# A change to a kernel

A Trainium2 kernel in raw Bass. Each change is traced through the code before it is run; then its result is given, and at the end why.

## The inputs

From the reference program:

~~~python
kernel_name = 'mk_gnn_ffn_d4_gnn_r32_e10b88'
~~~

The reference program's inputs, by name, type and shape:

~~~text
x: float32 [3125, 256]
src: int32 [53125]
dst: int32 [53125]
edge_attr_8: float32 [53125, 8]
edge_weight: float32 [53125]
L0_gnn_W: float32 [4, 256, 64]
L0_gnn_a_src: float32 [4, 64, 1]
L0_gnn_a_dst: float32 [4, 64, 1]
L0_ffn_router_w: float32 [8, 256]
L0_ffn_w1: float32 [8, 256, 256]
L0_ffn_b1: float32 [8, 256]
L0_ffn_w2: float32 [8, 256, 256]
L0_ffn_b2: float32 [8, 256]
L1_gnn_W_rel: float32 [256, 256]
L1_gnn_b_rel: float32 [256]
L1_gnn_W_root: float32 [256, 256]
L1_gnn_gamma: float32 [256]
L1_gnn_beta: float32 [256]
L1_ffn_W1: float32 [256, 1024]
L1_ffn_b1: float32 [1024]
L1_ffn_Wg: float32 [1024, 8]
L1_ffn_bg: float32 [8]
L1_ffn_Wd: float32 [8, 1024, 256]
L1_ffn_bd: float32 [8, 256]
L2_gnn_W1: float32 [256, 256]
L2_gnn_as1: float32 [256]
L2_gnn_ad1: float32 [256]
L2_gnn_b1: float32 [256]
L2_gnn_W2: float32 [256, 256]
L2_gnn_as2: float32 [256]
L2_gnn_ad2: float32 [256]
L2_gnn_b2: float32 [256]
L2_gnn_W3: float32 [256, 256]
L2_gnn_as3: float32 [256]
L2_gnn_ad3: float32 [256]
L2_gnn_b3: float32 [256]
L2_ffn_Wr: float32 [256, 8]
L2_ffn_br: float32 [8]
L2_ffn_ln_g: float32 [8, 256]
L2_ffn_ln_b: float32 [8, 256]
L2_ffn_W1: float32 [8, 256, 1024]
L2_ffn_b1: float32 [8, 1024]
L2_ffn_W2: float32 [8, 1024, 256]
L2_ffn_b2: float32 [8, 256]
L3_gnn_c1_w1: float32 [256, 256]
L3_gnn_c1_b1: float32 [256]
L3_gnn_c1_w2: float32 [256, 256]
L3_gnn_c1_b2: float32 [256]
L3_gnn_c1_g: float32 [256]
L3_gnn_c1_b: float32 [256]
L3_gnn_bn1_g: float32 [256]
L3_gnn_bn1_b: float32 [256]
L3_gnn_c2_w1: float32 [256, 256]
L3_gnn_c2_b1: float32 [256]
L3_gnn_c2_w2: float32 [256, 256]
L3_gnn_c2_b2: float32 [256]
L3_gnn_c2_g: float32 [256]
L3_gnn_c2_b: float32 [256]
L3_gnn_bn2_g: float32 [256]
L3_gnn_bn2_b: float32 [256]
L3_ffn_Wr: float32 [256, 8]
L3_ffn_br: float32 [8]
L3_ffn_W1: float32 [8, 256, 512]
L3_ffn_b1: float32 [8, 512]
L3_ffn_W2: float32 [8, 512, 256]
L3_ffn_b2: float32 [8, 256]
L3_ffn_gamma: float32 [256]
L3_ffn_beta: float32 [256]
~~~

## The kernel

This version passes the check below. Parts that the changes do not touch are left out, as marked.

~~~python
from contextlib import ExitStack
import concourse.bass as bass
from concourse import mybir
F32 = mybir.dt.float32
BF16 = mybir.dt.bfloat16
I32 = mybir.dt.int32
I16 = mybir.dt.int16
U16 = mybir.dt.uint16
ALU = mybir.AluOpType
ACT = mybir.ActivationFunctionType
AX_X = mybir.AxisListType.X
RMAX = bass.bass_isa.ReduceOp.max
PE, DVE, ACTIVATION = mybir.EngineType.PE, mybir.EngineType.DVE, mybir.EngineType.Activation
N, E, C = 3125, 53125, 256
P = 125
T = N // P
CH = E // P
KH = C // 128
GT = 5
NG = T // GT
GN = GT * P
PARTS = ((0, 3), (3, 2))
BLK = 20
TB = 5
GD = TB * BLK
GROUPS = -(-N // GD)
# ... lines 27 to 34 left out
BIG = 1.0e30
SPAN = 448
SPANS = tuple((a, min(a + SPAN, N)) for a in range(0, N, SPAN))
# ... lines 38 to 42 left out
class Phase:
    count = 0
# ... lines 45 to 58 left out
    def sb(self, name, shape, dt=F32):
        return self.stack.enter_context(self.nc.sbuf_tensor(self.tag + name, shape, dt))
    def psum(self, name, shape, dt=F32):
        return self.stack.enter_context(self.nc.psum_tensor(self.tag + name, shape, dt))
    def sem(self, name):
        self.sems.append(self.nc.alloc_semaphore(self.tag + name))
        return self.sems[-1]
    def block(self):
        return self.stack.enter_context(self.nc.Block())
class Steps:
    def __init__(self, eng, sem, base=0):
        self.eng, self.sem, self.base, self.n = eng, sem, base, 0
    def __call__(self, ins):
        self.n += 1
        ins.then_inc(self.sem, 1)
        self.eng.wait_ge(self.sem, self.base + self.n)
def tile(t):
    return bass.ds(t, 1)
def nodes(t, n=1):
    return bass.ds(t * P, n * P)
def rows(ap):
    return ap.rearrange("(t p) c -> p t c", p=P)
class Graph:
    def __init__(self, nc, stack):
        def sb(name, shape, dt=F32):
            return stack.enter_context(nc.sbuf_tensor(name, shape, dt))
# ... lines 85 to 87 left out
        self.weight = sb("edge_weight_col", [P, CH + PAD])
        self.iota = sb("node_number", [P, N + WIN], I16)
        self.ident = sb("identity", [128, 128])
        self.zeros = sb("zeros", [P, C + 2 * HEADS])
        self.ones = sb("ones", [128, P])
# ... lines 93 to 97 left out
        before = nc.s_assert_within(values[TB], 0, CH * BLOCKS)
# ... lines 99 to 112 left out
        count = eng.value_load(self.windows[0:1, 1, tile(r)], min_val=1, max_val=most)
        before = eng.value_load(self.windows[0:1, 2, tile(r)], min_val=0, max_val=most * ROUNDS)
# ... lines 115 to 136 left out
        ends = ph.sb("ends", [P, 2, CH])
# ... lines 138 to 142 left out
        both = ph.sb("both", [1, 2, 2, BLOCKS // 2])
        q = ph.sb("q", [1, 5, BLOCKS])
        qi = ph.sb("qi", [1, BLOCKS], I32)
        before = ph.sb("before", [1, BLOCKS], I32)
        round_ends = ph.sb("round_ends", [1, 2, ROUNDS])
        turned = ph.psum("turned", [1, 2, 2, 256])
        cleared = ph.sem("cleared")
# ... lines 150 to 153 left out
        step = ph.sem("step")
        ends_ready = ph.sem("ends_ready")
        joined = ph.sem("joined")
        reached = ph.sem("reached")
# ... lines 158 to 276 left out
    then(dve.scalar_tensor_tensor(out=var[:], in0=diff[:], scalar=0.25, in1=var[:], op0=ALU.mult, op1=ALU.add))
# ... lines 278 to 282 left out
def normalize(nc, g, X, XT, XN=None, unit_rows=False, twice=False, table=None):
# ... lines 284 to 294 left out
        turned = ph.psum("turned", [128, GT, 512])
        stat = ph.sem("stat")
        step = ph.sem("step")
# ... lines 298 to 302 left out
        stored = ph.sem("stored")
# ... lines 304 to 375 left out
def project(nc, g, XT, weight, out, bias=None, relu=False, table=None, fold=(), att=None):
# ... lines 377 to 381 left out
        vec = ph.sb("vec", [128, max(len(fold), 1), width])
        prod = ph.sb("prod", [128, width])
        b_all = ph.sb("b_all", [P, width])
        slot = ph.sb("slot", [128, GT, KH, P])
        acc = ph.psum("acc", [P, GT, 512])
        loaded = ph.sem("loaded")
        folded = ph.sem("folded")
# ... lines 389 to 392 left out
        stored = ph.sem("stored")
# ... lines 394 to 420 left out
            def feed(i, k):
                dve.tensor_copy(slot[:, k], XT[:, :, nodes(i * GT + k)]).then_inc(slot_ready, 1)
# ... lines 423 to 472 left out
def aggregate(nc, g, weights, M, AT):
    with Phase(nc) as ph:
        heavy = ph.sb("heavy", [ROWS, 4, T, GD])
        acc = ph.psum("acc", [128, 2, KH, 512])
# ... lines 477 to 485 left out
        def _(sp):
            def one(r, i, m):
                sp.wait_ge(added, r * KH + KH)
                for n in range(2):
                    slot = 2 * m + n
                    sp.dma_start(heavy[:, slot].rearrange("p h d -> p (h d)"), weights[bass.ds((r * 2 + n) * ROWS, ROWS), :]).then_inc(loaded[slot], 16)
# ... lines 492 to 496 left out
            def one(r, i, m):
                for n in range(2):
                    pe.wait_ge(loaded[2 * m + n], i * 16 + 16)
                for h in range(KH):
                    pe.wait_ge(kept, r * KH + h + 1)
                    for t in range(T):
                        last = pe.matmul(acc[:, m, h, 0:2 * GD], M[:, t, h * 128:(h + 1) * 128], heavy[0:P, 2 * m:2 * m + 2, t],
                                         start=(t == 0), stop=(t == T - 1))
                    last.then_inc(added, 1)
            over_pairs(pe, one)
        @block.scalar
        def _(act):
            def one(r, i, m):
                for h in range(KH):
                    act.wait_ge(added, (r + 2) * KH + h + 1)
                    act.activation(AT[:, h, bass.ds(r * (2 * GD), 2 * GD)], acc[:, m, h, 0:2 * GD], ACT.Copy).then_inc(kept, 1)
# ... lines 513 to 519 stand in the diff
        hi_i = ph.sb("hi_i", [P, CH + PAD], I32)
        hi = ph.sb("hi", [P, CH + PAD])
        lo = ph.sb("lo", [P, CH + PAD])
# ... lines 523 to 528 left out
        low = ph.sb("low", [P, 2, LEAD, P], BF16)
        low_more = ph.sb("low_more", [P, 2, P], BF16)
        heavy = ph.sb("heavy", [P, 2, PARTS_OF, LEAD, P], BF16)
        heavy_more = ph.sb("heavy_more", [P, 2, PARTS_OF, P], BF16)
        cell = ph.sb("cell", [P, 2, LEAD, BLK * T], BF16)
# ... lines 534 to 540 stand in the diff
        setup = ph.sem("setup")
        ready = ph.sem("ready")
        low_ready = ph.sem("low_ready")
# ... lines 544 to 547 left out
        block_kept = ph.sem("block_kept")
        flip_ready = ph.sem("flip_ready")
        flip_kept = ph.sem("flip_kept")
# ... lines 551 to 565 stand in the diff
            then(dve.tensor_copy(hi_i[:], scaled[:]))
            then(dve.tensor_scalar(hi_i[:], hi_i[:], 19, None, ALU.arith_shift_right))
            then(dve.tensor_copy(hi[:], hi_i[:]))
# ... lines 569 to 579 left out
            dve.sem_inc(block_kept, 2)
            dve.sem_inc(flip_kept, 4)
            def cells(out, b, c):
                dve.tensor_scalar(out, g.iota[:, 0:BLK * T], base[:, tile(b)], key[:, chunk_at(nc, c)], ALU.add, ALU.is_equal).then_inc(ready, 1)
            with dve.Fori(0, GROUPS) as j:
                for s, (first, rounds, before) in enumerate(g.blocks_of(nc, DVE, j)):
# ... lines 586 to 588 left out
                    dve.tensor_tensor(low[:, mine].rearrange("p a k n -> p (a k) n"), g.iota[:, 0:P].unsqueeze(1).to_broadcast([P, LEAD, P]),
                                      lo[:, chunk_at(nc, first, LEAD)].unsqueeze(2).to_broadcast([P, LEAD, P]), ALU.is_equal).then_inc(low_ready, 1)
# ... lines 591 to 605 left out
        def _(pe):
# ... lines 607 to 612 left out
            def loops(at, block_of):
                first = block_of * BLK
                for t in sorted({first // P, (first + BLK - 1) // P}):
                    lo, hi = max(first, t * P), min(first + BLK, t * P + P, LOOPED)
# ... lines 617 to 645 left out
            def turns(j):
                pe.wait_ge(block_kept, (j + 1) * TB + 2)
                for f, (a, e) in enumerate(FLIPS):
                    pe.wait_ge(flip_kept, j * len(FLIPS) + f + 1)
# ... lines 650 to 652 left out
            def step(j, looped=None):
# ... lines 654 to 662 left out
            for j in range(looped - 1):
                step(j, j + 1)
            with pe.Fori(looped - 1, GROUPS - 1) as j:
                step(j)
# ... lines 667 to 675 stand in the diff
                    for out, h in ((turned, 0), (sums[0:P, m], 1)):
                        last = act.activation(out[:, :, s * BLK:s * BLK + BLK].rearrange("p h d -> p d h"),
                                              acc[:, turn_of(nc, b), h, 0:BLK * T].rearrange("p a (d h) -> p (a d) h", h=T), ACT.Copy)
                    last.then_inc(block_kept, 1)
            def lays(j):
# ... lines 681 to 687 stand in the diff
                keeps(i * 2 + 1, i, 1)
                lays(i * 2 + 1)
# ... lines 690 to 694 left out
        def _(sp):
            sp.sem_inc(stored, 16)
            for m in range(2):
                sp.sem_inc(sums_stored[m], 16)
            with sp.Fori(0, GROUPS // 2) as i:
                for m in range(2):
                    j = i * 2 + m
# ... lines 702 to 711 stand in the diff
PIECES = ((0, 5), (5, 4), (9, 4), (13, 4))
def attend_edges(nc, g, table, a_dst, dst_flat, dst_row, X):
    W = C + HEADS
# ... lines 715 to 717 left out
    with Phase(nc) as ph:
# ... lines 719 to 726 left out
        index = ph.sb("index", [128, SETS, R_CH], I32)
# ... lines 728 to 730 left out
        spread = ph.sb("spread", [P, R_CH, P])
# ... lines 732 to 734 left out
        peak = ph.sb("peak", [P, SETS])
        minus = ph.sb("minus", [P, SETS])
        peak_of = ph.sb("peak_of", [P, T])
        factor = ph.sb("factor", [P, SETS, T])
        total = ph.sb("total", [P, T, W])
        den = ph.sb("den", [P, T, HEADS])
        acc = ph.psum("acc", [P, 2, 512])
# ... lines 742 to 748 left out
        step = ph.sem("step")
# ... lines 750 to 759 left out
        turned = ph.sem("turned")
# ... lines 761 to 763 left out
        raised = ph.sem("raised")
# ... lines 765 to 791 left out
            def one(r, m):
                pool.wait_ge(index_ready, r + 1)
                ended = pool.value_load(g.tiles[0:1, tile(r - 2), 2:3].rearrange("p r k -> p (r k)"), min_val=1, max_val=T * ROUNDS)
                for s, (lo, n) in enumerate(PIECES):
                    pool.wait_ge(spread_used, ended * NP + s + 1)
                    pool.nop(nofuse=True)
                    rows_of(r, m, lo, n)
# ... lines 799 to 812 left out
            def one(r, i, m):
                sp.wait_ge(ends_done, r + 1)
                sp.dma_start(dst_all[:, m], dst_row[bass.ds(r * GE, GE)].partition_broadcast(128)).then_inc(dst_loaded[m], 16)
# ... lines 816 to 834 left out
            def exponents(r, m):
                act.wait_ge(logit_ready, r + 1)
                act.activation(message[0:P, m, :, C:W], logit[:], ACT.Exp, bias=minus[:, m:m + 1]).then_inc(raised, 1)
            def one(r, i, m, coming):
                if coming > 0:
                    exponents(r + 1, (m + 1) % SETS)
                act.wait_ge(group_added, r + 1)
                act.activation(factor[:, m], peak_of[:], ACT.Exp, bias=minus[:, m:m + 1]).then_inc(factor_ready, 1)
                if coming >= SETS:
                    act.wait_ge(landed[m], (i + 1) * (16 * R_CH))
                    act.nop(nofuse=True)
                    indices(r + SETS, m)
                    ends_of(r + SETS, m, i + 1)
# ... lines 848 to 881 left out
            def spreads(r, t, v):
                for s, (lo, n) in enumerate(PIECES):
                    dve.wait_ge(spread_used, v * NP + s + 1)
                    dve.tensor_tensor(spread[:, lo:lo + n], g.iota[:, nodes(t)].unsqueeze(1).to_broadcast([P, n, P]),
                                      g.dstf[:, bass.ds(r * R_CH + lo, n)].unsqueeze(2).to_broadcast([P, n, P]),
                                      ALU.is_equal).then_inc(spread_ready, 1)
# ... lines 888 to 911 left out
            def one(r, i, m, coming):
                if coming > 0:
                    logits(r + 1, i + (m + 1) // SETS, (m + 1) % SETS, 0)
                    scales(r + 1, (m + 1) % SETS)
                (first, count, before), (first_next, _, _) = g.tiles_of(nc, DVE, r, 2)
                with dve.Fori(0, count) as q:
                    t = tile_at(nc, first, q)
                    v = before + q
                    after, t_after = visit_after(nc, r, q, first, count, first_next)
                    spreads(after, t_after, v + 1)
                    dve.wait_ge(factor_ready, r + 2)
                    dve.wait_ge(spread_used, v * NP + 2 * NP)
                    dve.tensor_tensor(peak_of[:, tile(t)], peak_of[:, tile(t)], peak[:, m:m + 1], ALU.max).then_inc(visit_added, 1)
                    o = total[:, tile(t), :].rearrange("p a c -> p (a c)")
                    dve.scalar_tensor_tensor(out=o, in0=o, scalar=factor[:, m, tile(t)], in1=acc[:, turn_of(nc, v), 0:W].rearrange("p a c -> p (a c)"),
                                             op0=ALU.mult, op1=ALU.add).then_inc(visit_added, 1)
                    dve.wait_ge(visit_added, v * 2 + 5)
                dve.sem_inc(group_added, 1)
# ... lines 930 to 967 left out
            def one(r, i, m, coming):
                if coming > 1:
                    terms(r + 2, (m + 2) % SETS, g.tiles_of(nc, PE, r + 2)[0])
                if coming > 0:
                    peaks(r + 1)
                (first, count, before), = g.tiles_of(nc, PE, r)
                with pe.Fori(0, count) as q:
                    v = before + q
                    at = acc[:, turn_of(nc, v), 0:W].rearrange("p a c -> p (a c)")
                    pe.wait_ge(visit_added, v * 2 + 1)
                    for s, (lo, n) in enumerate(PIECES):
                        pe.wait_ge(spread_ready, v * NP + s + 1)
                        pe.wait_ge(scaled, r * NP + s + 1)
                        for k in range(lo, lo + n):
                            last = pe.matmul(at, spread[:, k], message[0:P, m, k], start=(k == 0), stop=(k == R_CH - 1))
                        last.then_inc(spread_used, 1)
# ... lines 984 to 1002 left out
def route(nc, g, logits, picks, weight, guard=None):
    K = len(picks)
# ... lines 1005 to 1009 left out
        peak = ph.sb("peak", [P, T])
        key = ph.sb("key", [P, T])
        counted = ph.sem("counted")
        step = ph.sem("step")
        shifted = ph.sem("shifted")
        raised = ph.sem("raised")
# ... lines 1016 to 1049 left out
def place(nc, g, picks, owner, dest, plan):
    K = len(picks)
    KT = K * T
    MORE = N // UN
    UM = units_most(K)
    with Phase(nc) as ph:
        both = ph.sb("both", [P, T, NX])
# ... lines 1057 to 1064 left out
        shift = ph.sb("shift", [P, 1])
        row = ph.sb("row", [P, KT])
        begin_i = ph.sb("begin_i", [P, UM + 1], I32)
        begin = ph.sb("begin", [P, UM + 1])
# ... lines 1069 to 1080 left out
        taken = ph.sb("taken", [128, UM])
        whole = ph.sb("whole", [128, UM])
# ... lines 1083 to 1085 left out
        acc = ph.psum("acc", [P, 2, 512])
# ... lines 1087 to 1090 left out
        step = ph.sem("step")
# ... lines 1092 to 1193 left out
def split_rows(eng, out, in_, sem):
    eng.dma_start(out[0:WIDE], in_[0:WIDE]).then_inc(sem, 16)
    eng.dma_start(out[WIDE:P], in_[WIDE:P]).then_inc(sem, 16)
def collect_rows(nc, made, weight, K, X, keep=None):
# ... lines 1198 to 1205 left out
            def one(i, m):
                sp.wait_ge(used, i * (GT * K) + GT * K)
                for k in range(K):
                    split_rows(sp, got[:, m, k], made[bass.ds(wasted(K) + k * N + i * GN, GN), :].rearrange("(t p) c -> p t c", p=P), loaded[m])
# ... lines 1210 to 1243 left out
        turned = ph.psum("turned", [128, 512])
# ... lines 1245 to 1248 left out
        cleared = ph.sem("cleared")
# ... lines 1250 to 1374 left out
            def feed(v, first=False):
                dve.wait_ge(got_ready, v + unused + 1)
                if not first:
                    dve.wait_ge(unit_turned, v)
                dve.nop(nofuse=True)
                dve.tensor_copy(rows_in[:], got[0:P, slot_at(v, unused)].rearrange("p a c -> p (a c)")).then_inc(rows_ready, 1)
# ... lines 1381 to 1409 left out
def sparse_experts(nc, g, logits, XN, X, table, made, K, guard=None, keep=False, **weights):
    with ExitStack() as st:
        weight = st.enter_context(nc.sbuf_tensor(f"weight{Phase.count}", [P, T, K], F32))
        plan = st.enter_context(nc.sbuf_tensor(f"plan{Phase.count}", [P, 3, NX], I32))
# ... lines 1414 to 1420 left out
        collect_rows(nc, made, weight, K, X, keep=XN if keep else None)
def experts(nc, g, XT, share, out, w1, b1, w2, hidden, gain=None, offset=None, pairs=4, choose=None):
# ... lines 1423 to 1536 left out
        acc = ph.psum("acc", [128, 4, 512])
# ... lines 1538 to 1569 left out
def norm_over_nodes(nc, g, F, gamma, beta, relu, add=None):
# ... lines 1571 to 1574 left out
        minus = ph.sb("minus", [128, KH])
        var = ph.sb("var", [128, KH])
        root = ph.sb("root", [128, KH])
        scale = ph.sb("scale", [128, KH])
        shift = ph.sb("shift", [128, KH])
        tmp = ph.sb("tmp", [128, KH])
        loaded = ph.sem("loaded")
        step = ph.sem("step")
# ... lines 1583 to 1631 left out
        turned = ph.psum("turned", [P, GT, 512])
# ... lines 1633 to 1660 left out
def hidden_logits(nc, g, XT, w1, b1, wg, bg, logits):
    hidden = w1.shape[-1]
    HC = hidden // 128
    with Phase(nc) as ph:
# ... lines 1665 to 1678 left out
        turned = ph.sem("turned")
# ... lines 1680 to 1689 left out
        def _(pe):
            pe.wait_ge(loaded, 64)
            with pe.Fori(0, NG) as i:
# ... lines 1693 to 1705 left out
                for m, (first, count) in enumerate(PARTS):
# ... lines 1707 to 1711 left out
                    last.then_inc(turned, 1)
        @block.scalar
        def _(act):
            act.wait_ge(loaded, 64)
            with act.Fori(0, NG) as i:
                for m, (first, count) in enumerate(PARTS):
                    act.wait_ge(gate_done, i * 2)
                    for c in range(HC):
                        act.wait_ge(up_done, i * UP + m * HC + c + 1)
                        act.activation(hid[:, m, c, 0:count * P], up[:, c % 4, 0:count * P], ACT.Gelu,
                                       bias=b1s[:, c:c + 1]).then_inc(hid_ready, 1)
        @block.vector
        def _(dve):
            dve.wait_ge(loaded, 64)
            with dve.Fori(0, NG) as i:
                for m, (first, count) in enumerate(PARTS):
                    dve.wait_ge(gate_done, i * 2 + m + 1)
                    dve.wait_ge(turned, i * 2)
                    dve.tensor_scalar(gate_row[:, m, 0:count * P], gate[:, m, 0:count * P], bgs[:, 0:1], None, ALU.add).then_inc(row_ready, 1)
                for m, (first, count) in enumerate(PARTS):
# ... lines 1732 to 1933 stand in the diff
            pe.wait_ge(folded, FOLDS)
            for b, (lo, hi) in enumerate(SPANS):
# ... lines 1936 to 1966 stand in the diff
        slot = ph.sb("slot", [P, GT, C])
        raised = ph.sem("raised")
# ... lines 1969 to 1972 left out
        def _(act):
            with act.Fori(0, NG) as i:
                for k in range(GT):
                    act.wait_ge(slot_turned, i * GT + k + 1)
                    act.activation(slot[:, k], R[:, tile(i * GT + k), :].rearrange("p a c -> p (a c)"), ACT.Gelu).then_inc(raised, 1)
        if XT is not None:
            @block.tensor
            def _(pe):
                pe.sem_inc(slot_turned, GT)
                with pe.Fori(0, NG) as i:
                    for k in range(GT):
                        pe.wait_ge(raised, i * GT + k + 1)
# ... lines 1985 to 2006 left out
def route_whole(nc, g, XT, weight, bias, number, share):
    with Phase(nc) as ph:
# ... lines 2009 to 2019 left out
        peak = ph.sb("peak", [1, 1])
# ... lines 2021 to 2024 left out
        acc = ph.psum("acc", [P, 512])
        loaded = ph.sem("loaded")
        counted = ph.sem("counted")
        step = ph.sem("step")
# ... lines 2029 to 2031 left out
        raised = ph.sem("raised")
        top_ready = ph.sem("top_ready")
        spread = ph.sem("spread")
# ... lines 2035 to 2091 left out
        step = ph.sem("step")
# ... lines 2093 to 2113 left out
        minus = ph.sb("minus", [P, T])
# ... lines 2115 to 2118 left out
        step = ph.sem("step")
# ... lines 2120 to 2126 left out
        stored = ph.sem("stored")
# ... lines 2128 to 2220 left out
def build(nc, arrays, begin=0, end=8):
    d = {name: nc.dram_tensor("in_" + name, a.shape, mybir.dt.from_np(a.dtype), kind="ExternalInput").ap()
         for name, a in arrays.items()}
    result = nc.dram_tensor("out", (N, C), F32, kind="ExternalOutput").ap()
    edge_table = nc.dram_tensor("edge_table", (N, C + HEADS), F32, kind="Internal").ap()
# ... lines 2226 to 2232 stand in the diff
        XT = top.enter_context(nc.sbuf_tensor("XT", [128, KH, N], F32))
        g = Graph(nc, top)
        load_graph(nc, g, d["src"], d["dst"], d["edge_weight"], d["x"], X)
        if begin <= 0 < end:
            normalize(nc, g, X, XT)
            with ExitStack() as st:
                a_dst = st.enter_context(nc.sbuf_tensor("a_dst", [P, T, HEADS], F32))
                with ExitStack() as s2:
                    H = s2.enter_context(nc.sbuf_tensor("H", [P, T, C + 2 * HEADS], F32))
# ... lines 2242 to 2248 stand in the diff
                logits = st.enter_context(nc.sbuf_tensor("logits0", [P, T, NX], F32))
                normalize(nc, g, X, XT, XN, table=table)
                project(nc, g, XT, d["L0_ffn_router"], logits)
# ... lines 2252 to 2264 left out
        if begin <= 3 < end:
            with ExitStack() as st:
# ... lines 2267 to 2271 left out
                sparse_experts(nc, g, logits, XN, X, table, made, K=1, hidden=4 * C, w1=w1.unsqueeze(0), b1=b1.unsqueeze(1), w2=wd, b2=bd)
        if begin <= 4 < end:
            normalize(nc, g, X, XT, unit_rows=True)
# ... lines 2275 to 2281 stand in the diff
                        gelu_rows(nc, g, R, X=X)
        if begin <= 5 < end:
# ... lines 2284 to 2290 left out
        if begin <= 6 < end:
            with ExitStack() as st:
# ... lines 2293 to 2295 left out
                for n in "12":
                    c = "L3_gnn_c" + n
                    with ExitStack() as s2:
                        H = s2.enter_context(nc.sbuf_tensor("H3" + n, [P, T, C], F32))
# ... lines 2300 to 2324 left out
~~~

## The check

Each version is built for the chip and then run in the instruction-level simulator with its race detector on. The run must end, and the outputs must be finite and agree with the reference within bounds. A version can fail by a data race, a semaphore race, a deadlock, NaN or inf, wrong values, a read of memory that it has not written, or a refusal by the build. The simulator fills memory that was never written with NaN and refuses most reads of bytes that still belong to an earlier tile.

## Change 1, to the kernel above

~~~diff
--- before.py
+++ after.py
@@ -513,7 +513,7 @@
             over_pairs(act, one)
 FLIPS = tuple((a, min(a + 4, T)) for a in range(0, T, 4))
 ROWS = 128
-def count_edges(nc, g, counts, weights):
+def count_edges(nc, g, absent, turned_counts, weights):
     with Phase(nc) as ph:
         srcf = ph.sb("srcf", [P, CH + PAD])
         scaled = ph.sb("scaled", [P, CH + PAD])
@@ -534,7 +534,9 @@
         cell_more = ph.sb("cell_more", [P, 2, BLK * T], BF16)
         turned = ph.sb("turned", [P, T, GD])
         sums = ph.sb("sums", [ROWS, 2, T, GD])
-        total = ph.sb("total", [GD, N], U16)
+        total = ph.sb("total", [GD, N], BF16)
+        big = ph.sb("big", [GD, 1])
+        whole = ph.sb("whole", [128, T, GD], U16)
         acc = ph.psum("acc", [P, 2, 2, 512])
         flip = ph.psum("flip", [GD, 4, 512])
         based = ph.sem("based")
@@ -551,15 +553,26 @@
         cleared = ph.sem("cleared")
         stored = ph.sem("stored")
         sums_stored = [ph.sem(f"sums_stored{m}") for m in range(2)]
+        whole_ready = ph.sem("whole_ready")
+        whole_stored = ph.sem("whole_stored")
         block = ph.block()
         SETUP = 9 + 2 * PARTS_OF - 1
         @block.gpsimd
         def _(pool):
             pool.iota(base_i[:], pattern=[[BLK * T, BLOCKS]], base=0, channel_multiplier=0).then_inc(based, 1)
+            pool.memset(whole[:], 0.0).then_inc(whole_ready, 1)
+            pool.sem_inc(whole_stored, 16)
+            pool.wait_ge(whole_ready, 1)
+            with pool.Fori(0, GROUPS) as j:
+                pool.wait_ge(block_kept, j * TB + (TB + 2))
+                pool.wait_ge(whole_stored, j * 16 + 16)
+                pool.nop(nofuse=True)
+                pool.tensor_copy(whole[0:P], turned[:]).then_inc(whole_ready, 1)
         @block.vector
         def _(dve):
             then = Steps(dve, setup)
             dve.memset(sums[:], 0.0).then_inc(cleared, 1)
+            dve.memset(big[:], BIG).then_inc(cleared, 1)
             then(dve.tensor_copy(ident16[:], g.ident[0:P, 0:P]))
             then(dve.tensor_copy(srcf[:], g.src[0:P]))
             then(dve.tensor_scalar(scaled[:], srcf[:], 4195.0, None, ALU.mult))
@@ -667,9 +680,10 @@
             turns(GROUPS - 1)
         @block.scalar
         def _(act):
-            act.wait_ge(cleared, 1)
+            act.wait_ge(cleared, 2)
             def keeps(j, i, m):
                 act.wait_ge(sums_stored[m], i * 16 + 16)
+                act.wait_ge(whole_ready, j + 1)
                 for s in range(TB):
                     b = j * TB + s
                     act.wait_ge(block_used, b + 3)
@@ -681,7 +695,7 @@
                 act.wait_ge(stored, j * 16 + 16)
                 for f, (a, e) in enumerate(FLIPS):
                     act.wait_ge(flip_ready, j * len(FLIPS) + f + 1)
-                    act.activation(total[:, a * P:e * P], flip[:, f % 4, 0:(e - a) * P], ACT.Copy).then_inc(flip_kept, 1)
+                    act.activation(total[:, a * P:e * P], flip[:, f % 4, 0:(e - a) * P], ACT.Relu, scale=-BIG, bias=big[:, 0:1]).then_inc(flip_kept, 1)
             keeps(0, 0, 0)
             with act.Fori(0, GROUPS // 2 - 1) as i:
                 lays(i * 2)
@@ -702,10 +716,14 @@
                     sp.wait_ge(block_kept, j * TB + (TB + 2))
                     sp.dma_start(weights[bass.ds(j * ROWS, ROWS), :], sums[:, m].rearrange("p h d -> p (h d)")).then_inc(sums_stored[m], 16)
                     sp.wait_ge(flip_kept, (j + 1) * len(FLIPS) + 4)
-                    sp.dma_start(counts[bass.ds(j * GD, GD), :], total[:]).then_inc(stored, 16)
+                    sp.dma_start(absent[bass.ds(j * GD, GD), :], total[:]).then_inc(stored, 16)
+                    sp.wait_ge(whole_ready, j + 2)
+                    sp.nop(nofuse=True)
+                    sp.dma_start(turned_counts[:, bass.ds(j * GD, GD)].rearrange("(h n) d -> n h d", n=128), whole[:]).then_inc(whole_stored, 16)
             for m in range(2):
                 sp.wait_ge(sums_stored[m], 8 * GROUPS + 16)
             sp.wait_ge(stored, 16 * GROUPS + 16)
+            sp.wait_ge(whole_stored, 16 * GROUPS + 16)
 PARTS_OF = 3
 FROM = 3
 SETS = 3
@@ -1732,202 +1750,215 @@
                     dve.wait_ge(turned, i * 2 + m + 1)
                     dve.tensor_copy(logits[:, bass.ds(i * GT + first, count), :],
                                     back[:, m, 0:count * NX].rearrange("p (t e) -> p t e", e=NX)).then_inc(kept, 1)
-def attend_nodes(nc, g, counts, XT, weight, a_src, a_dst, bias, out):
-    W = 6
+SLOTS_E = 6
+PASSES = (3, 7, 11, 15, 18)
+def attend_nodes(nc, g, absent, turned_counts, XT, weight, a_src, a_dst, bias, out):
+    UNITS = NG * T
     with Phase(nc) as ph:
-        e_room = ph.sb("e_room", [128, 2, N])
-        e = e_room[0:P]
+        e = ph.sb("e", [128, SLOTS_E, GN])
+        room_e = e[:].rearrange("p k n -> p (k n)")
         taken = [0]
         def room(n):
             taken[0] += n
-            return e_room[:, 1, taken[0] - n:taken[0]]
-        w = room(KH * (C + 1)).rearrange("p (h n) -> p h n", h=KH)
+            return room_e[:, taken[0] - n:taken[0]]
+        w = room(KH * (C + 2)).rearrange("p (h n) -> p h n", h=KH)
         vec = room(2 * C).rearrange("p (a n) -> p a n", a=2)
         prod = room(C)
         col = room(KH)
         wide = room(KH * P).rearrange("p (h n) -> p h n", h=KH)
-        x_tile = room(GT * KH * P).rearrange("p (k h n) -> p k h n", k=GT, h=KH)
-        H = ph.sb("H", [P, T, C + 1])
+        x_tile = ph.sb("x_tile", [128, GT, KH, P])
+        diag = x_tile[0:P]
+        H = ph.sb("H", [P, T, C + 2])
         S = ph.sb("S", [P, N])
-        count = ph.sb("count", [P, 3, N], U16)
-        pen = ph.sb("pen", [P, N], BF16)
-        e_low = ph.sb("e_low", [P, N])
-        eT = ph.sb("eT", [P, 4, 4, P])
-        peak = ph.sb("peak", [P, 2])
-        low = ph.sb("low", [P, T])
-        minus = ph.sb("minus", [P, 2])
-        den = ph.sb("den", [P, 2])
+        pen = ph.sb("pen", [P, 2, N], BF16)
+        reached = ph.sb("reached", [P, N], BF16)
+        count = ph.sb("count", [128, SLOTS_E, GN], U16)
+        shift = ph.sb("shift", [P, 2, 2, GN])
+        s_col = ph.sb("s_col", [P, T])
+        s_low = ph.sb("s_low", [P, T])
+        d_col = ph.sb("d_col", [P, T])
+        peak = ph.sb("peak", [P, T])
+        both = ph.sb("both", [P, GT, 2])
+        den = ph.sb("den", [P, GT])
         b_all = ph.sb("b_all", [P, C])
-        turned = ph.psum("turned", [P, 4, 512])
-        acc = ph.psum("acc", [P, 2, 512])
-        count_ready = [ph.sem(f"count_ready{k}") for k in range(3)]
-        count_free = ph.sem("count_free")
+        acc = ph.psum("acc", [P, GT, 512])
+        spread = ph.psum("spread", [P, 3, 512])
         loaded = ph.sem("loaded")
+        pen_loaded = [ph.sem(f"pen_loaded{k}") for k in range(2)]
+        count_loaded = [ph.sem(f"count_loaded{k}") for k in range(SLOTS_E)]
+        step = ph.sem("step")
         folded = ph.sem("folded")
         s_done = ph.sem("s_done")
         s_kept = ph.sem("s_kept")
         x_tile_ready = ph.sem("x_tile_ready")
         projected = ph.sem("projected")
         h_kept = ph.sem("h_kept")
-        pen_made = ph.sem("pen_made")
+        columns_ready = ph.sem("columns_ready")
         masked = ph.sem("masked")
-        minus_step = ph.sem("minus_step")
+        diag_ready = ph.sem("diag_ready")
+        shift_done = ph.sem("shift_done")
+        shift_kept = ph.sem("shift_kept")
         low_ready = ph.sem("low_ready")
-        e_low_ready = ph.sem("e_low_ready")
         leaky_ready = ph.sem("leaky_ready")
+        bounded = ph.sem("bounded")
         raised = ph.sem("raised")
         weighed = ph.sem("weighed")
-        run_turned = ph.sem("run_turned")
-        run_kept = ph.sem("run_kept")
-        run_used = ph.sem("run_used")
-        den_ready = ph.sem("den_ready")
+        unit_used = ph.sem("unit_used")
         acc_free = ph.sem("acc_free")
         block = ph.block()
-        RUNS = -(-T // 4)
         FOLDS = 5 * KH
-        banks = [turned[:, b] for b in range(4)] + [acc[:, 0]]
-        def over_tiles(eng, one, begin=0):
-            with eng.Fori(begin, T // W) as i:
-                for k in range(W):
-                    one(i * W + k, i, k)
-            one(T - 1, T // W, 0)
         @block.sync
         def _(sp):
             sp.dma_start(w[:, :, 0:C], weight.rearrange("(h p) n -> p h n", p=128)).then_inc(loaded, 16)
             sp.dma_start(vec[:, 0], a_src.partition_broadcast(128)).then_inc(loaded, 16)
             sp.dma_start(vec[:, 1], a_dst.partition_broadcast(128)).then_inc(loaded, 16)
             sp.dma_start(b_all[:], bias.partition_broadcast(P)).then_inc(loaded, 16)
-            def one(t, i, k):
-                sp.wait_ge(count_free, t + 1)
-                sp.dma_start(count[:, k % 3], counts[nodes(t), :]).then_inc(count_ready[k % 3], 16)
-            over_tiles(sp, one)
+            def tile_pen(t):
+                if t < T:
+                    if t >= 2:
+                        sp.wait_ge(masked, t - 1)
+                    split_rows(sp, pen[:, t % 2], absent[nodes(t), :], pen_loaded[t % 2])
+            def unit_count(v):
+                if v < UNITS:
+                    if v >= SLOTS_E:
+                        sp.wait_ge(weighed, v - SLOTS_E + 1)
+                    q, a = divmod(v, T)
+                    sp.dma_start(count[:, v % SLOTS_E], turned_counts[a * 128:(a + 1) * 128, q * GN:(q + 1) * GN]).then_inc(count_loaded[v % SLOTS_E], 16)
+            tile_pen(0)
+            tile_pen(1)
+            for v in range(SLOTS_E):
+                unit_count(v)
+            for t in range(GT):
+                tile_pen(t + 2)
+            for q in range(NG):
+                for u in range(T):
+                    unit_count(q * T + u + SLOTS_E)
+                    if u in PASSES:
+                        tile_pen((q + 1) * GT + PASSES.index(u) + 2)
         @block.vector
         def _(dve):
-            dve.sem_inc(count_free, 3)
-            dve.sem_inc(acc_free, 2)
-            then = Steps(dve, folded)
+            then = Steps(dve, step)
+            fold = Steps(dve, folded)
             dve.wait_ge(loaded, 64)
             for h in range(KH):
-                then(dve.tensor_tensor(prod, w[:, h, 0:C], vec[:, 0], ALU.mult))
-                then(dve.tensor_reduce(col[:, h:h + 1], prod, AX_X, ALU.add))
-                then(dve.tensor_scalar(wide[:, h], g.ones[:], col[:, h:h + 1], None, ALU.mult))
-                then(dve.tensor_tensor(prod, w[:, h, 0:C], vec[:, 1], ALU.mult))
-                then(dve.tensor_reduce(w[:, h, C:C + 1], prod, AX_X, ALU.add))
-            def feed(begin, end):
-                with dve.Fori(begin, end) as i:
-                    for k in range(GT):
-                        dve.wait_ge(projected, i * GT + k + 1)
-                        dve.tensor_copy(x_tile[:, k], XT[:, :, nodes(i * GT + k)]).then_inc(x_tile_ready, 1)
-            def lows(begin, end, count):
-                dve.wait_ge(h_kept, GT + end)
-                dve.tensor_scalar(low[:, begin:end], H[:, begin:end, C], 0.2, None, ALU.mult).then_inc(low_ready, 1)
-                dve.wait_ge(low_ready, count)
-            def d_of(t):
-                return H[:, tile(t), C:C + 1].rearrange("p a c -> p (a c)")
-            def mask(t, i, k, before=None):
-                s = k % 2
-                dve.wait_ge(count_ready[k % 3], (i * 2 + k // 3 + 1) * 16)
-                dve.tensor_scalar(pen[:], count[:, k % 3], 0.0, -BIG, ALU.is_equal, ALU.mult).then_inc(pen_made, 1)
-                dve.wait_ge(pen_made, t + 1)
-                if before is not None:
-                    dve.wait_ge(run_turned, before * RUNS)
+                fold(dve.tensor_tensor(prod, w[:, h, 0:C], vec[:, 0], ALU.mult))
+                fold(dve.tensor_reduce(w[:, h, C:C + 1], prod, AX_X, ALU.add))
+                fold(dve.tensor_scalar(wide[:, h], g.ones[:], w[:, h, C:C + 1], None, ALU.mult))
+                fold(dve.tensor_tensor(prod, w[:, h, 0:C], vec[:, 1], ALU.mult))
+                fold(dve.tensor_reduce(w[:, h, C + 1:C + 2], prod, AX_X, ALU.add))
+            def feed(i):
+                for k in range(GT):
+                    dve.wait_ge(projected, i * GT + k + 1)
+                    dve.tensor_copy(x_tile[:, k], XT[:, :, (i * GT + k) * P:(i * GT + k + 1) * P]).then_inc(x_tile_ready, 1)
+            def highest(t):
+                dve.wait_ge(pen_loaded[t % 2], (t // 2 + 1) * 32)
+                dve.wait_ge(masked, t)
                 dve.nop(nofuse=True)
-                dve.tensor_tensor_reduce(out=e[:, s], in0=S[:], in1=pen[:], scale=1.0, scalar=0.0, op0=ALU.add,
-                                         op1=ALU.max, accum_out=peak[:, s:s + 1]).then_inc(masked, 1)
-                dve.wait_ge(masked, t + 1)
-                then = Steps(dve, minus_step, t * 3)
-                then(dve.tensor_scalar(peak[:, s:s + 1], peak[:, s:s + 1], d_of(t), None, ALU.add))
-                then(dve.scalar_tensor_tensor(out=peak[:, s:s + 1], in0=peak[:, s:s + 1], scalar=0.2, in1=peak[:, s:s + 1],
-                                              op0=ALU.mult, op1=ALU.max))
-                then(dve.tensor_scalar(minus[:, s:s + 1], peak[:, s:s + 1], -1.0, None, ALU.mult))
-            def leaky(t, k):
-                dve.wait_ge(e_low_ready, t + 1)
-                dve.scalar_tensor_tensor(out=e[:, k % 2], in0=e[:, k % 2], scalar=d_of(t), in1=e_low[:], op0=ALU.add, op1=ALU.max).then_inc(leaky_ready, 1)
-            def one(t, i, k, begins=True, masks=True, ends=True):
-                s = k % 2
-                if begins:
-                    leaky(t, k)
-                if masks:
-                    mask(t + 1, i, k + 1, before=t)
-                dve.wait_ge(raised, t + 1)
-                dve.tensor_tensor_reduce(out=e[:, s], in0=e[:, s], in1=count[:, k % 3], scale=1.0, scalar=0.0, op0=ALU.mult,
-                                         op1=ALU.add, accum_out=den[:, s:s + 1]).then_inc(weighed, 1)
-                dve.wait_ge(weighed, t + 1)
-                dve.tensor_scalar(den[:, s:s + 1], den[:, s:s + 1], 1e-16, None, ALU.add).then_inc(count_free, 1)
-                dve.wait_ge(count_free, t + 4)
-                dve.reciprocal(den[:, s:s + 1], den[:, s:s + 1]).then_inc(den_ready, 1)
-                if ends:
-                    end(t - 1, k - 1, through=t)
-            def end(t, k, through):
-                s = k % 2
-                dve.wait_ge(den_ready, through)
-                dve.wait_ge(run_used, through * RUNS)
-                dve.scalar_tensor_tensor(out=out[:, tile(t), :].rearrange("p a c -> p (a c)"), in0=acc[:, s, 0:C], scalar=den[:, s:s + 1],
-                                         in1=b_all[:], op0=ALU.mult, op1=ALU.add).then_inc(acc_free, 1)
-            feed(0, 2)
-            dve.wait_ge(s_kept, len(SPANS))
-            lows(0, GT, 1)
-            mask(0, 0, 0)
-            feed(2, NG - 1)
-            leaky(0, 0)
-            feed(NG - 1, NG)
-            lows(GT, T, 2)
-            for k in range(W):
-                one(k, 0, k, begins=k > 0, ends=k > 0)
-            with dve.Fori(1, T // W) as i:
-                for k in range(W):
-                    one(i * W + k, i, k)
-            one(T - 1, T // W, 0, masks=False)
-            end(T - 1, 0, through=T)
+                dve.tensor_tensor_reduce(out=reached[:], in0=S[:], in1=pen[:, t % 2], scale=1.0, scalar=0.0, op0=ALU.subtract,
+                                         op1=ALU.max, accum_out=peak[:, t:t + 1]).then_inc(masked, 1)
+            def shifts(q):
+                p, d = peak[:, q * GT:(q + 1) * GT], d_col[:, q * GT:(q + 1) * GT]
+                dve.wait_ge(masked, (q + 1) * GT)
+                then(dve.tensor_tensor(p, p, d, ALU.add))
+                then(dve.scalar_tensor_tensor(out=p, in0=p, scalar=0.2, in1=p, op0=ALU.mult, op1=ALU.max))
+                then(dve.tensor_tensor(both[:, :, 0], d, p, ALU.subtract))
+                then(dve.scalar_tensor_tensor(out=both[:, :, 1], in0=d, scalar=0.2, in1=p, op0=ALU.mult, op1=ALU.subtract))
+                if q:
+                    dve.wait_ge(shift_done, q)
+                dve.nop(nofuse=True)
+                dve.tensor_tensor(diag.rearrange("p k h n -> p (k h) n"), g.ident[0:P, 0:P].unsqueeze(1).to_broadcast([P, 2 * GT, P]),
+                                  both[:].rearrange("p k a -> p (k a)").unsqueeze(2).to_broadcast([P, 2 * GT, P]), ALU.mult).then_inc(diag_ready, 1)
+            def leaky(q, u):
+                v = q * T + u
+                dve.wait_ge(low_ready, v + 1)
+                o = e[0:P, v % SLOTS_E]
+                dve.scalar_tensor_tensor(out=o, in0=shift[:, q % 2, 0], scalar=s_col[:, u:u + 1], in1=o, op0=ALU.add, op1=ALU.max).then_inc(leaky_ready, 1)
+            def weigh(q, u):
+                v = q * T + u
+                k = v % SLOTS_E
+                dve.wait_ge(raised, v + 1)
+                dve.wait_ge(count_loaded[k], (v // SLOTS_E + 1) * 16)
+                dve.nop(nofuse=True)
+                dve.tensor_tensor(e[0:P, k], e[0:P, k], count[0:P, k], ALU.mult).then_inc(weighed, 1)
+            def end(q):
+                dve.wait_ge(unit_used, (q + 1) * T)
+                then(dve.tensor_scalar(den[:], acc[:, :, C:C + 1].rearrange("p k a -> p (k a)"), 1e-16, None, ALU.add))
+                then(dve.reciprocal(den[:], den[:]))
+                for k in range(GT):
+                    dve.scalar_tensor_tensor(out=out[:, q * GT + k], in0=acc[:, k, 0:C], scalar=den[:, k:k + 1],
+                                             in1=b_all[:], op0=ALU.mult, op1=ALU.add).then_inc(acc_free, 1)
+            for i in range(NG):
+                feed(i)
+                if i == 0:
+                    dve.wait_ge(s_kept, len(SPANS))
+                highest(i)
+            dve.wait_ge(h_kept, T + GT)
+            then(dve.tensor_copy(s_col[:], H[:, :, C]))
+            then(dve.tensor_scalar(s_low[:], s_col[:], 0.2, None, ALU.mult))
+            then(dve.tensor_copy(d_col[:], H[:, :, C + 1]))
+            dve.memset(H[:, :, C:C + 1], 1.0).then_inc(columns_ready, 1)
+            shifts(0)
+            for q in range(NG):
+                for u in range(T):
+                    leaky(q, u)
+                    if u == 1 and q:
+                        end(q - 1)
+                    if u:
+                        weigh(q, u - 1)
+                    if u in PASSES and q < NG - 1:
+                        highest((q + 1) * GT + PASSES.index(u))
+                    if u == PASSES[-1] + 1 and q < NG - 1:
+                        shifts(q + 1)
+                weigh(q, T - 1)
+            end(NG - 1)
         @block.scalar
         def _(act):
-            def spread_low(t, k):
-                act.wait_ge(masked, t + 1)
-                act.wait_ge(leaky_ready, t)
-                act.activation(e_low[:], e[:, k % 2], ACT.Identity, bias=low[:, tile(t)], scale=0.2).then_inc(e_low_ready, 1)
-            def exponents(t, k):
-                s = k % 2
-                act.wait_ge(leaky_ready, t + 1)
-                act.wait_ge(minus_step, t * 3 + 3)
-                act.activation(e[:, s], e[:, s], ACT.Exp, bias=minus[:, s:s + 1]).then_inc(raised, 1)
-            def keep(t, begin, end):
-                for r in range(begin, end):
-                    n = min(4, T - 4 * r)
-                    act.wait_ge(run_used, t * RUNS + max(r - 3, 0))
-                    act.wait_ge(run_turned, t * RUNS + r + 1)
-                    act.activation(eT[:, r % 4, 0:n], turned[:, r % 4, 0:n * P].rearrange("p (a n) -> p a n", a=n),
-                                   ACT.Copy).then_inc(run_kept, 1)
-            def one(t, k, coming=2):
-                keep(t, 0, 4)
-                if coming > 0:
-                    exponents(t + 1, k + 1)
-                keep(t, 4, RUNS - 1)
-                if coming > 1:
-                    spread_low(t + 2, k + 2)
-                keep(t, RUNS - 1, RUNS)
             for b, (lo, hi) in enumerate(SPANS):
                 act.wait_ge(s_done, b + 1)
-                act.activation(S[:, lo:hi], banks[b % GT][:, 0:hi - lo], ACT.Copy).then_inc(s_kept, 1)
+                act.activation(S[:, lo:hi], acc[:, b % GT, 0:hi - lo], ACT.Copy).then_inc(s_kept, 1)
             act.wait_ge(s_kept, len(SPANS))
             act.sem_inc(h_kept, GT)
-            def keep_h(begin, end):
-                with act.Fori(begin, end) as i:
-                    for k in range(GT):
-                        act.wait_ge(projected, (i + 1) * GT + k + 1)
-                        act.activation(H[:, tile(i * GT + k), :].rearrange("p a c -> p (a c)"), banks[k][:, 0:C + 1],
-                                       ACT.Copy).then_inc(h_kept, 1)
-            keep_h(0, NG - 2)
-            act.wait_ge(low_ready, 1)
-            spread_low(0, 0)
-            keep_h(NG - 2, NG)
-            exponents(0, 0)
-            act.wait_ge(low_ready, 2)
-            spread_low(1, 1)
-            with act.Fori(0, T // W - 1) as i:
-                for k in range(W):
-                    one(i * W + k, k)
-            for t in range(T - 1 - W, T):
-                one(t, t % W, coming=min(T - 1 - t, 2))
+            with act.Fori(0, NG) as i:
+                for k in range(GT):
+                    act.wait_ge(projected, (i + 1) * GT + k + 1)
+                    act.activation(H[:, tile(i * GT + k), :].rearrange("p a c -> p (a c)"), acc[:, k, 0:C + 2],
+                                   ACT.Copy).then_inc(h_kept, 1)
+            act.wait_ge(columns_ready, 1)
+            def keep_shift(q):
+                act.wait_ge(shift_done, q + 1)
+                for j in range(3):
+                    n = min(2, GT - 2 * j)
+                    act.activation(shift[:, q % 2, :, 2 * j * P:(2 * j + n) * P].rearrange("p a (t n) -> p a t n", t=n),
+                                   spread[:, j, 0:n * 2 * P].rearrange("p (t a n) -> p a t n", t=n, a=2), ACT.Copy).then_inc(shift_kept, 1)
+                act.wait_ge(shift_kept, 3 * (q + 1))
+            def low(q, u):
+                v = q * T + u
+                if v >= SLOTS_E:
+                    act.wait_ge(unit_used, v - SLOTS_E + 1)
+                act.activation(e[0:P, v % SLOTS_E], shift[:, q % 2, 1], ACT.Identity, bias=s_low[:, u:u + 1]).then_inc(low_ready, 1)
+            def bounds(q, u):
+                v = q * T + u
+                o = e[0:P, v % SLOTS_E]
+                act.wait_ge(leaky_ready, v + 1)
+                act.activation(o, o, ACT.Relu, scale=-1.0, bias=g.ones[0:P, 0:1]).then_inc(bounded, 1)
+            def exponents(q, u):
+                v = q * T + u
+                o = e[0:P, v % SLOTS_E]
+                act.wait_ge(bounded, v + 1)
+                act.activation(o, o, ACT.Exp, scale=-1.0, bias=g.ones[0:P, 0:1]).then_inc(raised, 1)
+            keep_shift(0)
+            low(0, 0)
+            low(0, 1)
+            for q in range(NG):
+                for u in range(T):
+                    bounds(q, u)
+                    if u < T - 2:
+                        low(q, u + 2)
+                    elif q < NG - 1:
+                        low(q + 1, u + 2 - T)
+                    exponents(q, u)
+                    if u == T - 4 and q < NG - 1:
+                        keep_shift(q + 1)
         @block.tensor
         def _(pe):
             pe.sem_inc(projected, GT)
@@ -1936,31 +1967,37 @@
                 if b >= GT:
                     pe.wait_ge(s_kept, b - GT + 1)
                 for h in range(KH):
-                    last = pe.matmul(banks[b % GT][:, 0:hi - lo], wide[:, h], XT[:, h, lo:hi], start=(h == 0), stop=(h == KH - 1))
+                    last = pe.matmul(acc[:, b % GT, 0:hi - lo], wide[:, h], XT[:, h, lo:hi], start=(h == 0), stop=(h == KH - 1))
                 last.then_inc(s_done, 1)
             with pe.Fori(0, NG) as i:
                 for k in range(GT):
                     pe.wait_ge(x_tile_ready, i * GT + k + 1)
                     pe.wait_ge(h_kept, i * GT + k + 1)
                     for h in range(KH):
-                        last = pe.matmul(banks[k][:, 0:C + 1], x_tile[:, k, h], w[:, h], start=(h == 0), stop=(h == KH - 1))
+                        last = pe.matmul(acc[:, k, 0:C + 2], x_tile[:, k, h], w[:, h], start=(h == 0), stop=(h == KH - 1))
                     last.then_inc(projected, 1)
             pe.wait_ge(h_kept, T + GT)
-            def one(t, i, k):
-                s = k % 2
-                pe.wait_ge(weighed, t + 1)
-                for r in range(RUNS):
-                    pe.wait_ge(run_kept, t * RUNS + max(r - 3, 0))
-                    for a in range(4 * r, min(4 * r + 4, T)):
-                        last = pe.transpose(turned[:, r % 4, (a % 4) * P:(a % 4 + 1) * P], e[:, s, a * P:(a + 1) * P], g.ident[0:P, 0:P])
-                    last.then_inc(run_turned, 1)
-                pe.wait_ge(acc_free, t + 1)
-                for r in range(RUNS):
-                    pe.wait_ge(run_kept, t * RUNS + r + 1)
-                    for a in range(4 * r, min(4 * r + 4, T)):
-                        last = pe.matmul(acc[:, s, 0:C], eT[:, r % 4, a % 4], H[:, a, 0:C], start=(a == 0), stop=(a == T - 1))
-                    last.then_inc(run_used, 1)
-            over_tiles(pe, one)
+            pe.wait_ge(columns_ready, 1)
+            def spreads(q):
+                pe.wait_ge(diag_ready, q + 1)
+                if q:
+                    pe.wait_ge(shift_kept, 3 * q)
+                for k in range(GT):
+                    last = pe.matmul(spread[:, k // 2, k % 2 * 2 * P:(k % 2 + 1) * 2 * P], g.ones[0:P, 0:P], diag[:, k].rearrange("p a n -> p (a n)"),
+                                     start=True, stop=True)
+                last.then_inc(shift_done, 1)
+            spreads(0)
+            for q in range(NG):
+                if q:
+                    pe.wait_ge(acc_free, q * GT)
+                for u in range(T):
+                    v = q * T + u
+                    if u == PASSES[-1] + 3 and q < NG - 1:
+                        spreads(q + 1)
+                    pe.wait_ge(weighed, v + 1)
+                    for k in range(GT):
+                        last = pe.matmul(acc[:, k, 0:C + 1], e[0:P, v % SLOTS_E, k * P:(k + 1) * P], H[:, u, 0:C + 1], start=(u == 0), stop=(u == T - 1))
+                    last.then_inc(unit_used, 1)
 def gelu_rows(nc, g, R, XT=None, X=None):
     with Phase(nc) as ph:
         turned = ph.psum("turned", [128, GT, 512])
@@ -2226,7 +2263,8 @@
     dst_row = nc.dram_tensor("dst_row", (E,), I16, kind="Internal").ap()
     table = nc.dram_tensor("node_table", (N, C), F32, kind="Internal").ap()
     made = nc.dram_tensor("made", (wasted(2) + 2 * N, C), F32, kind="Internal").ap()
-    counts = nc.dram_tensor("edge_counts", (GROUPS * GD, N), U16, kind="Internal").ap()
+    absent = nc.dram_tensor("edge_absent", (GROUPS * GD, N), BF16, kind="Internal").ap()
+    turned_counts = nc.dram_tensor("edge_counts", (T * 128, GROUPS * GD), U16, kind="Internal").ap()
     weights = nc.dram_tensor("edge_sums", (GROUPS * ROWS, T * GD), F32, kind="Internal").ap()
     with ExitStack() as top:
         X = top.enter_context(nc.sbuf_tensor("X", [P, T, C], F32))
@@ -2242,7 +2280,7 @@
                     project(nc, g, XT, d["L0_gnn_W"], H, fold=((HEADS, d["L0_gnn_a_src"]), (HEADS, d["L0_gnn_a_dst"])),
                             table=((edge_table, 0, C + HEADS),), att=a_dst)
                 attend_edges(nc, g, edge_table, a_dst, d["dst_flat"], dst_row, X)
-            count_edges(nc, g, counts, weights)
+            count_edges(nc, g, absent, turned_counts, weights)
         if begin <= 1 < end:
             with ExitStack() as st:
                 XN = st.enter_context(nc.sbuf_tensor("XN0", [P, T, C], F32))
@@ -2275,7 +2313,7 @@
             for n in "123":
                 with ExitStack() as st:
                     R = st.enter_context(nc.sbuf_tensor("R2" + n, [P, T, C], F32))
-                    attend_nodes(nc, g, counts, XT, *(d[f"L2_gnn_{name}{n}"] for name in ("W", "as", "ad", "b")), R)
+                    attend_nodes(nc, g, absent, turned_counts, XT, *(d[f"L2_gnn_{name}{n}"] for name in ("W", "as", "ad", "b")), R)
                     if n < "3":
                         gelu_rows(nc, g, R, XT=XT)
                     else:
~~~

### Trace

1. The diff, in order.
- `count_edges`: signature takes `absent, turned_counts`; `total` becomes BF16; new `big [GD,1]`, `whole [128,T,GD]` U16 (5000 B a partition); semaphores `whole_ready`, `whole_stored`; a Pool memset and copy loop; a DVE memset of `big`; ACT waits `cleared` 2 and `whole_ready`; the flip copy becomes a Relu; SP gains a store.
- `attend_nodes`: rewritten over 125 units (5 destination groups q by 25 source tiles u), with `e` and `count` rings of 6, `pen` ring of 2, `shift` ring of 2, PSUM `acc` 5 banks and `spread` 3.
- `build`: two DRAM tensors replace `counts`; the calls follow.

2. Pool loop in `count_edges`. Does the copy see a finished `turned`? It waits `block_kept` at j*5+7; DVE gave 2 and ACT 5 per group, so at j=0 seven means all five blocks. `block_kept` rides on the second activation (`sums`); the first writes `turned` earlier on the same queue, which the Trainium skill's PSUM page calls strict FIFO for ScalarE. ACT overwrites `turned` in `keeps(j)` after `whole_ready >= j+1`: the memset gives 1, copy j-1 gives j+1. At j=0 that is the memset, at j=31 copy 30. This closes the hazard.

3. `whole`: copy j waits `whole_stored` at 16j+16, which is Pool's own 16 plus j finished stores. SP's store j waits `whole_ready` j+2, hence copy j. Could Pool's 16 and SP's first 16 be confused? The first store follows copy 0, which follows Pool's 16; ordered. The final wait is 528 = 16*32+16. Pool waits for the memset before copying; rows 125–127 stay zero.

4. Can the new waits form a cycle? `keeps(j)` needs copy j-1, which needs store j-2, which needs `flip_kept` for j-2, given by `lays(j-2)`, already behind ACT. SP reaches store j only after `lays(j)`, and of SP's stores `lays(j)` waits only for store j-1 of `total`. No cycle.

5. Mask values: Relu(BIG - BIG*count) is 1e30 at 0, 0 at 1, and 0 for more. BF16 holds 1e30. `big` is covered by `cleared` 2. The store view `(h n) d -> n h d` with n=128 is [128,25,100], matching `whole`; row a*128+n of `turned_counts` is source a*125+n, and 25*128 rows by 3200 columns are all written. Whether 5 KB more fits in this phase cannot be formed, as `LEAD` and other sizes are left out.

6. Space in `attend_nodes`, bytes a partition: old about 110000 (e_room 25000, H 25700, S 12500, count 18750, pen 6250, e_low 12500, eT 8000, rest). New about 96000 (e 15000, x_tile 5000, H 25800, S 12500, pen 12500, reached 6250, count 7500, shift 10000, rest). It shrinks. PSUM is 5+3 = 8 banks.

7. Aliases. `w`, `vec`, `prod`, `col`, `wide` take 516+512+256+2+250 = 1536 of 3750 floats, so slots 0 to 2. `low(0,0)` writes slot 0 after `columns_ready`, which DVE issues after `h_kept` 30, so every projection matmul has read `w`, and S was kept before that. `diag` overlays `x_tile`, first written in `shifts(0)` after the same wait. Both are safe.

8. Setup counts. Folding makes 5 per h, 10 = `FOLDS`. S: seven spans, b=5 waits `s_kept` 1 for bank 0. `feed(i)` waits `projected` i*5+k+1 with 5 preset, so x_tile k has been consumed. DVE alternates `feed` and `highest`; `feed(1)` needs projections of group 0, which need only `h_kept` up to 5, preset by ACT after S. SP issues pens 2 to 6 as `masked` reaches 1 to 5, so `highest(0..4)` all find data. No stall.

9. Pens: two DMAs add 32 on `pen_loaded[t%2]`. Can pen t+2 feed pen t's wait? It is issued after `masked` t+1, thus after `highest(t)`. In the main loop `highest(7)` is at u=11, pen 7 is issued at SP's u=3 after `weighed` 4, which DVE gives at u=4. For q=0, u=18: pen 9 is issued at SP's u=11, after `weighed` 12. Fine. `reached` in BF16 is only a discarded output; `peak` is F32 and the accumulating op is max. Operand forms are as in the earlier `tensor_tensor_reduce`, with subtract replacing add of a negative.

10. `shifts(q)`: `both` holds d-p and 0.2d-p; PE with ones broadcasts the diagonals: k=0,1 in bank 0, 2,3 in bank 1, 4 in bank 2, 250 columns each. The second `start=True` in a bank clears bits, not data, per the Trainium skill's PSUM page, and nothing accumulates there. `keep_shift` reads after `shift_done`; the next spread waits `shift_kept` 3q. `shift[(q+1)%2]` is rewritten at ACT's u=21 of group q, after every leaky of q-1. `both` and `diag` rewriting follows `shift_done`.

11. Units. v=0: low 1, leaky 1, bounds, exp, weigh, PE. v=6: `low` waits `unit_used` 1, so PE has released slot 0; count 6 waits `weighed` 1. `count_loaded[0]` wait for v=6 is 32. For v=124: slot 4, wait 21*16; its loads are v=4,10,...,124, 21 of them. The algebra: max((s+d)-p, 0.2(s+d)-p), then exp(1-relu(1-x)) = exp(min(x,1)), so absent pairs stay finite and count 0 removes them. H column C is 1.0 after `s_col` and `d_col` handling, giving the denominator; `d_col` uses column C+1, untouched by the memset.

12. Group boundary, q=1: PE waits `acc_free` 5 before unit 25. DVE does leaky(1,0), leaky(1,1), then `end(0)`, waiting `unit_used` 25; weigh(0,24) already ran. `low(1,1)`, v=26, needs `unit_used` 21, available. PE `spreads(1)` before unit 21 needs `diag_ready` 2, from DVE at u=19. ACT's `keep_shift(1)` at u=21 needs units through 20; weigh(20) needs exponents(20), done before. exponents(21) precedes `keep_shift`, so DVE's weigh(21) is free. The last `end(4)` waits 125. No cycle, and `den` reuse is ordered through `acc_free` and PE.

13. Other uses of `counts` in the left-out lines of `build` cannot be seen; the printed calls all changed. Weighing: no fault followed to failure. The riskiest access is ACT's rewrite of `turned` beside the Pool copy, closed by `act.wait_ge(whole_ready, j + 1)`; the next is the `e` ring, closed by `act.wait_ge(unit_used, v - SLOTS_E + 1)`. A pass is expected, with space in `count_edges` the residual doubt.

Verdict before the run: it passes the check (chance of passing: 82 in 100).

### Result

The version passed the check.

## Why change 1 passed

A near version produced NaN or inf:

~~~text
NonfiniteError: dt.float32@p28_e_set:[[3125, 125], [1, 625]]_acted has 305 nonfinite elements, 0.39039999999999997%
~~~

From that version to this one:

~~~diff
--- before.py
+++ after.py
@@ -1751,5 +1751,5 @@
                     dve.tensor_copy(logits[:, bass.ds(i * GT + first, count), :],
                                     back[:, m, 0:count * NX].rearrange("p (t e) -> p t e", e=NX)).then_inc(kept, 1)
-SLOTS_E = 5
+SLOTS_E = 6
 PASSES = (3, 7, 11, 15, 18)
 def attend_nodes(nc, g, absent, turned_counts, XT, weight, a_src, a_dst, bias, out):
@@ -1801,4 +1801,5 @@
         low_ready = ph.sem("low_ready")
         leaky_ready = ph.sem("leaky_ready")
+        bounded = ph.sem("bounded")
         raised = ph.sem("raised")
         weighed = ph.sem("weighed")
@@ -1879,5 +1880,5 @@
                 dve.wait_ge(count_loaded[k], (v // SLOTS_E + 1) * 16)
                 dve.nop(nofuse=True)
-                dve.scalar_tensor_tensor(out=e[0:P, k], in0=e[0:P, k], scalar=3.0, in1=count[0:P, k], op0=ALU.min, op1=ALU.mult).then_inc(weighed, 1)
+                dve.tensor_tensor(e[0:P, k], e[0:P, k], count[0:P, k], ALU.mult).then_inc(weighed, 1)
             def end(q):
                 dve.wait_ge(unit_used, (q + 1) * T)
@@ -1936,19 +1937,26 @@
                     act.wait_ge(unit_used, v - SLOTS_E + 1)
                 act.activation(e[0:P, v % SLOTS_E], shift[:, q % 2, 1], ACT.Identity, bias=s_low[:, u:u + 1]).then_inc(low_ready, 1)
+            def bounds(q, u):
+                v = q * T + u
+                o = e[0:P, v % SLOTS_E]
+                act.wait_ge(leaky_ready, v + 1)
+                act.activation(o, o, ACT.Relu, scale=-1.0, bias=g.ones[0:P, 0:1]).then_inc(bounded, 1)
             def exponents(q, u):
                 v = q * T + u
                 o = e[0:P, v % SLOTS_E]
-                act.wait_ge(leaky_ready, v + 1)
-                act.activation(o, o, ACT.Exp).then_inc(raised, 1)
+                act.wait_ge(bounded, v + 1)
+                act.activation(o, o, ACT.Exp, scale=-1.0, bias=g.ones[0:P, 0:1]).then_inc(raised, 1)
             keep_shift(0)
             low(0, 0)
+            low(0, 1)
             for q in range(NG):
                 for u in range(T):
-                    if u < T - 1:
-                        low(q, u + 1)
+                    bounds(q, u)
+                    if u < T - 2:
+                        low(q, u + 2)
                     elif q < NG - 1:
-                        low(q + 1, 0)
+                        low(q + 1, u + 2 - T)
                     exponents(q, u)
-                    if u == T - 3 and q < NG - 1:
+                    if u == T - 4 and q < NG - 1:
                         keep_shift(q + 1)
         @block.tensor
~~~

The easiest break was in the values: the softmax exponent is taken for every source and destination pair, including pairs with no edge. `peak` is a maximum over `S` minus `pen`, started at `scalar=0.0`, so it covers no absent pair. An absent source can score far above that peak, and a plain `Exp` of such a difference overflows before `count` can zero it.

`bounds` prevents this. It stores relu(1 - x), and `exponents` then computes `ACT.Exp` with `scale=-1.0` and a bias of one, which is exp(min(x, 1)). Present pairs lie at or below zero apart from rounding, so they keep their value. Absent pairs stay finite, and the multiply by `count` removes them.

The near version ran `act.activation(o, o, ACT.Exp)` first and applied `op0=ALU.min` with 3.0 on the Vector engine afterwards. Its message names the activation output of `e`: row step 3125 is five slots of 625, and 305 of 125*625 = 78125 elements is 0.3904%.

The rule that decides comes from the check, as its message shows: no inf in the output of an activation. By the code's arithmetic that later min would have turned inf into 3 and count 0 into 0, so a wrong final output does not follow (not run). `bounded` orders the two activations. The sixth slot goes with `low` running two units ahead.

On a chip. No chip run of this version is shown, and a pass in the simulator leaves that open.

The trace in hindsight. Step 11 decided it: "exp(1-relu(1-x)) = exp(min(x,1)), so absent pairs stay finite and count 0 removes them" is the fact that the near run confirms. Its counts hold on recount: slot 4, wait 21*16, 21 loads. 

Step 13 ranked memory reuse as riskiest and passed over the overflow that the near run met. Step 2 rests on ScalarE queue order, which the Trainium skill gives as strict FIFO without stating completion order; the pass shows no race reported in the simulator.

The result settles the open space doubt of step 5 and the unseen `build` lines of step 13.

To carry over. When a softmax computes every pair and masks by multiplying with a count after the exponential, check that masked scores are bounded before the exponential, since a clamp placed after it leaves inf in the intermediate.
